# A change to a kernel

A Trainium2 kernel in raw Bass. Each change is traced through the code before it is run; then its result is given, and at the end why.

## The reference

~~~python
import numpy as np
import jax
import jax.numpy as jnp
def _softmax(x, axis=-1):
    return jax.nn.softmax(x, axis=axis)
def _gelu(x):
    return jax.nn.gelu(x, approximate=True)
def _silu(x):
    return jax.nn.silu(x)
def _sigmoid(x):
    return jax.nn.sigmoid(x)
def _layernorm(x, axis=-1, eps=1e-05):
    m = jnp.mean(x, axis=axis, keepdims=True)
    v = jnp.var(x, axis=axis, keepdims=True)
    return (x - m) / jnp.sqrt(v + eps)
def _scatter_add(tgt, idx, src, axis=0):
    return tgt.at[idx].add(src)
def _segment_sum(src, seg, n):
    return jax.ops.segment_sum(src, seg, n)
kernel_name = 'mk_cond_resid_d1_seqx_r8_a8d91d'
def setup_inputs(seed: int=0):
    np.random.seed(seed)
    _w = jnp.asarray
    def _rec_inputs():
        import jax
        import jax.numpy as jnp
        _rk = jax.random.key(seed)
        x = -0.000125 + 0.9999 * jax.random.normal(jax.random.fold_in(_rk, 1), (128, 32, 512), jnp.float32)
        _lenS = 32 - jax.random.randint(jax.random.fold_in(_rk, 7), (128,), 0, max(1, 32 // 4) + 1, jnp.int32)
        _lenS2 = 32 - jax.random.randint(jax.random.fold_in(_rk, 8), (128,), 0, max(1, 32 // 4) + 1, jnp.int32)
        itok_B_3_7 = jax.random.randint(jax.random.fold_in(_rk, 11), (128,), 3, 8, jnp.int32)
        return (x, itok_B_3_7)
    x, itok_B_3_7 = _rec_inputs()
    def _L0_cond_setup():
        import jax, jax.numpy as jnp
        import numpy as np
        MAX_LORAS, OUT, IN = (8, 512, 512)
        B, S = (4, 256)
        key = jax.random.key(seed)
        k1, k2, k3 = jax.random.split(key, 3)
        x = jax.random.normal(k1, (B, S, IN), dtype=jnp.float32)
        weight = jax.random.normal(k2, (MAX_LORAS, OUT, IN), dtype=jnp.float32) * 0.02
        adapter_ids = jax.random.randint(k3, (B,), 0, MAX_LORAS, dtype=jnp.int32)
        return {'x': x, 'weight': weight, 'adapter_ids': adapter_ids}
    _L0_cond_all = _L0_cond_setup()
    _L0_cond_in = {k: v for k, v in _L0_cond_all.items() if k in ('weight',)}
    del _L0_cond_all
    return {'x': x, 'itok_B_3_7': itok_B_3_7, 'L0_cond_weight': _L0_cond_in['weight']}
def reference(x, itok_B_3_7, L0_cond_weight):
    import jax
    import jax.numpy as jnp
    def _L0_cond_ref(x, weight, adapter_ids):
        import jax, jax.numpy as jnp
        import numpy as np
        MAX_LORAS, OUT, IN = (8, 512, 512)
        B, S = (4, 256)
        w = weight[adapter_ids]
        return jnp.einsum('bsi,boi->bso', x, w)
    x = x + _L0_cond_ref(x, L0_cond_weight, itok_B_3_7)
    return x
_drawn_inputs = setup_inputs
def setup_inputs(seed=0):
    import zlib
    import numpy as np
    out = dict(_drawn_inputs(seed))
    spreads = {}
    factors = {}
    for name, (base, spread) in spreads.items():
        noise = np.random.default_rng([zlib.crc32(name.encode()), seed]).standard_normal(out[name].shape)
        drawn = base * np.exp(spread * noise) if base else spread * noise
        out[name] = jnp.asarray(drawn.astype(out[name].dtype))
    for name, factor in factors.items():
        out[name] = (out[name] * factor).astype(out[name].dtype)
    return out
~~~

## The kernel

This version passes the check below. Lines that stand in the diff are not repeated here, as marked.

~~~python
from contextlib import ExitStack
import numpy as np
import concourse.bass as bass
from concourse import mybir
from concourse.alu_op_type import AluOpType as ALU
B, S, D, ADAPTERS = 128, 32, 512, 8
P = 128
SEQS = P // S
MIN_TILES = B // SEQS
MAX_TILES = (B + ADAPTERS * (SEQS - 1)) // SEQS
# ... lines 11 to 32 stand in the diff
        def sb(name, shape, dt):
            return ctx.enter_context(nc.sbuf_tensor(name, shape, dt))
        def ps(name, shape, dt):
            return ctx.enter_context(nc.psum_tensor(name, shape, dt))
        def sem(name):
            return ctx.enter_context(nc.semaphore(name))
        w_hi = sb("w_hi", [P, ADAPTERS, CHUNKS, D], f32r)
        w_lo = sb("w_lo", [P, ADAPTERS, CHUNKS, D], f32r)
        w_raw = [sb(f"w_raw{n}", [P, CHUNKS, D], f32) for n in range(W_BUFS)]
        x_raw = [sb(f"x_raw{n}", [P, SEQS, CHUNKS, S], f32) for n in range(X_BUFS)]
        xt_hi = [sb(f"xt_hi{n}", [P, CHUNKS, SEQS, S], f32r) for n in range(XT_BUFS)]
        xt_lo = [sb(f"xt_lo{n}", [P, CHUNKS, SEQS, S], f32r) for n in range(XT_BUFS)]
        out_tile = [sb(f"out_tile{n}", [P, D], f32) for n in range(OUT_BUFS)]
        row_of = sb("row_of", [P, MAX_TILES], i32)
        seq_of = sb("seq_of", [1, SLOTS], i32)
        spare = sb("spare", [1, TAIL_SLOTS], f32)
# ... lines 49 to 82 stand in the diff
        own_ready = sem("own_ready")
        counts_ready = sem("counts_ready")
        ranks_ready = sem("ranks_ready")
        slots_ready = sem("slots_ready")
        slots_summed = sem("slots_summed")
        seqs_ready = sem("seqs_ready")
        rows_ready = sem("rows_ready")
        tables_ready = sem("tables_ready")
        route_step = sem("route_step")
# ... lines 92 to 97 stand in the diff
        w_hi_ready = sem("w_hi_ready")
        w_lo_ready = sem("w_lo_ready")
# ... lines 100 to 112 stand in the diff
            else:
# ... lines 114 to 180 stand in the diff
            pool.wait_ge(identity_clean, 1)
# ... lines 182 to 188 stand in the diff
                    out=out_rows, out_offset=bass.IndirectOffsetOnAxis(ap=row_of[:, t:t + 1], axis=0),
# ... lines 190 to 202 stand in the diff
                if j >= W_BUFS:
# ... lines 204 to 253 stand in the diff
            def link(ins):
# ... lines 255 to 294 stand in the diff
                for c in range(chunks.start, chunks.stop):
                    wait_w_loaded(dve, j, c)
                nc.vector.tensor_tensor(diagonal, diagonal, identity[:, chunks, :], ALU.add).then_inc(w_plus_one, 1)
            def split_weight(j, c):
                dve.wait_ge(w_hi_ready, j * CHUNKS + c + 1)
                nc.vector.tensor_tensor(w_lo[:, j, c, :], w_raw[j % W_BUFS][:, c, :], w_hi[:, j, c, :].bitcast(f32),
                                        ALU.subtract).then_inc(w_lo_ready, 1)
            def split_x(t):
                dve.wait_ge(x_hi_ready, t + 1)
                nc.vector.tensor_tensor(xt_lo[t % XT_BUFS][:, :, :, :],
# ... lines 305 to 319 stand in the diff
                last = nc.vector.tensor_scalar(row_of[rows, :], by_place[rows, m, :], float(S),
# ... lines 321 to 371 stand in the diff
                    multiply(t, rank_of(t))
def kernel(**inputs):
    import concourse.bacc as bacc
    from concourse.bass_utils import run_bass_kernel_spmd
    x = np.asarray(inputs["x"])
    weight = np.asarray(inputs["L0_cond_weight"])
    x_t = np.zeros((B + 1, P, CHUNKS, S), x.dtype)
    x_t[:B] = x.reshape(B, S, CHUNKS, P).transpose(0, 3, 2, 1)
    w_t = np.ascontiguousarray(weight.reshape(ADAPTERS, D, CHUNKS, P).transpose(0, 3, 2, 1))
    arrays = {"in_x": x_t, "in_ids": np.ascontiguousarray(inputs["itok_B_3_7"]), "in_weight": w_t}
    nc = bacc.Bacc("TRN2", target_bir_lowering=False, num_devices=1)
    args = [nc.dram_tensor(name, a.shape, mybir.dt.from_np(a.dtype), kind="ExternalInput").ap()
            for name, a in arrays.items()]
    out = nc.dram_tensor("out", (B + TAIL_SLOTS, S, D), mybir.dt.float32, kind="ExternalOutput").ap()
    routed_adapter_kernel(nc, *args, out)
    result = run_bass_kernel_spmd(nc, [arrays], core_ids=[0])
    return np.asarray(result.results[0]["out"])[:B]
~~~

## The check

Each version is built for the chip and then run in the instruction-level simulator with its race detector on. The run must end, and the outputs must be finite and agree with the reference within bounds. A version can fail by a data race, a semaphore race, a deadlock, NaN or inf, wrong values, a read of memory that it has not written, or a refusal by the build. The simulator fills memory that was never written with NaN and refuses most reads of bytes that still belong to an earlier tile.

## Change 1, to the kernel above

~~~diff
--- before.py
+++ after.py
@@ -11,22 +11,28 @@
 SLOTS = SEQS * MAX_TILES
 CHUNKS = D // P
 X_BUFS = 6
-XT_BUFS = 3
+XT_BUFS = 4
 W_BUFS = 3
-OUT_BUFS = 4
-ROUND = MIN_TILES // ADAPTERS
-SP_STORES_FROM = MIN_TILES - ROUND
+OUT_BANKS = 4
+OUT_BUFS = 8
+LEAD = XT_BUFS - 1
+TAIL_FROM = 30
+PAIR = 2
 FIRST_SLOTS = 4 * SEQS
-WARM_UP = 30
+FIRST_ADAPTER = ADAPTERS - 1
+FIRST_KEY = 2048
+WARM = 2 * P
+WARM_UPS = (8, 5, 2, 28)
 NO_ROW = B * S
 NO_SEQ = B
-TAIL_SLOTS = SLOTS - SEQS * SP_STORES_FROM
+TAIL_SLOTS = SLOTS - SEQS * TAIL_FROM
 KEY = ADAPTERS
-MAX_KEY = MIN_TILES * KEY + ADAPTERS - 1
+MAX_KEY = B * KEY + ADAPTERS - 1 + FIRST_KEY
+IN_TABLE = "the table is written from slots that the program has counted itself, all below this bound"
 def routed_adapter_kernel(nc, x_t, ids, w_t, out):
     f32, f32r, bf16, i32 = (mybir.dt.float32, mybir.dt.float32r, mybir.dt.bfloat16, mybir.dt.int32)
     COPY = mybir.ActivationFunctionType.Copy
-    SP_ENGINE = mybir.EngineType.SP
+    SP_ENGINE, ACT_ENGINE = mybir.EngineType.SP, mybir.EngineType.Activation
     out_rows = out.rearrange("b s d -> (b s) d")
     ctx = ExitStack()
     with ctx:
@@ -49,34 +55,36 @@
         seq_to = sb("seq_to", [1, TAIL_SLOTS], i32)
         rank_of_tile = sb("rank_of_tile", [1, MAX_TILES], i32)
         tile_count = sb("tile_count", [1, 1], i32)
+        tail_count = sb("tail_count", [1, 1], i32)
         identity = sb("identity", [P, CHUNKS, P], f32)
         earlier = sb("earlier", [P, P], bf16)
-        ones = sb("ones", [P, P], bf16)
+        ones = sb("ones", [P, WARM], bf16)
+        eights = sb("eights", [P, P], bf16)
         adapter_no = sb("adapter_no", [P, ADAPTERS], f32)
-        slot_no = sb("slot_no", [P, SLOTS], f32)
+        key_base = sb("key_base", [1, ADAPTERS], bf16)
+        place_no = sb("place_no", [P, SLOTS], f32)
         seq_off = sb("seq_off", [P, P], bf16)
         row_in_seq = sb("row_in_seq", [P, 1], i32)
         row_base = sb("row_base", [P, 1], f32)
         ids_i = sb("ids_i", [P, 1], i32)
         is_own = sb("is_own", [P, ADAPTERS], bf16)
         tiles_i = sb("tiles_i", [P, ADAPTERS], i32)
-        key = sb("key", [P, ADAPTERS], f32)
         sorted_key = sb("sorted_key", [1, ADAPTERS], i32)
         masked = sb("masked", [P, ADAPTERS], f32)
         own_key = sb("own_key", [P, 1], f32)
         own_rank = sb("own_rank", [P, 1], f32)
         own_rank_b = sb("own_rank_b", [P, 1], bf16)
-        start_slot = sb("start_slot", [P, 1], f32)
-        slot = sb("slot", [P, 1], f32)
+        first_tile = sb("first_tile", [P, 1], f32)
+        place = sb("place", [P, 1], f32)
         in_slot = sb("in_slot", [P, SLOTS], bf16)
         tiles_f = sb("tiles_f", [1, 1], f32)
         warm = sb("warm", [1, 1], f32)
-        out_ps = [ps(f"out_ps{n}", [P, D], f32) for n in range(OUT_BUFS)]
-        count_ps = ps("count_ps", [P, 2, ADAPTERS], f32)
+        out_ps = [ps(f"out_ps{n}", [P, D], f32) for n in range(OUT_BANKS)]
+        count_ps = ps("count_ps", [P, 3, ADAPTERS], f32)
         slot_ps = ps("slot_ps", [P, SLOTS], f32)
         rank_ps = ps("rank_ps", [1, MAX_TILES], f32)
-        warm_ps = ps("warm_ps", [P, P], f32)
-        counts, earlier_own = count_ps[:, 0, :], count_ps[:, 1, :]
+        warm_ps = ps("warm_ps", [P, WARM], f32)
+        keys, counts, earlier_own = count_ps[:, 0, :], count_ps[:, 1, :], count_ps[:, 2, :]
         ids_loaded = sem("ids_loaded")
         constants_ready = sem("constants_ready")
         identity_clean = sem("identity_clean")
@@ -92,6 +100,7 @@
         x_loaded = [sem(f"x_loaded{n}") for n in range(X_BUFS)]
         w0_loaded = [sem(f"w0_loaded{c}") for c in range(CHUNKS)]
         w_loaded = [sem(f"w_loaded{n}") for n in range(W_BUFS)]
+        x0_half_ready = sem("x0_half_ready")
         x_hi_ready = sem("x_hi_ready")
         x_lo_ready = sem("x_lo_ready")
         w_plus_one = sem("w_plus_one")
@@ -100,13 +109,13 @@
         product_ready = sem("product_ready")
         out_copied = sem("out_copied")
         stored = [sem(f"stored{n}") for n in range(OUT_BUFS)]
-        tail_stored = [sem(f"tail_stored{n}") for n in range(OUT_BUFS)]
-        CONSTANTS = {"ones": 1, "adapter_no": 2, "earlier": 3, "slot_no": 4, "seq_off": 5, "row_in_seq": 6, "identity": 7}
+        tail_stored = sem("tail_stored")
+        all_stored = sem("all_stored")
+        CONSTANTS = {"ones": 1, "eights": 2, "adapter_no": 3, "key_base": 5, "earlier": 6, "place_no": 7, "seq_off": 8,
+                     "row_in_seq": 9, "identity": 10}
         def load_rank_0(eng, chunks):
-            a = eng.value_load(sorted_key[0:1, 0:1], min_val=0, max_val=MAX_KEY) & (KEY - 1)
             for c in chunks:
-                eng.dma_start(w_raw[0][:, c, :], w_t[bass.ds(a, 1), :, c, :].rearrange("a p o -> (a p) o")
-                              ).then_inc(w0_loaded[c], 16)
+                eng.dma_start(w_raw[0][:, c, :], w_t[FIRST_ADAPTER, :, c, :]).then_inc(w0_loaded[c], 16)
         def wait_w_loaded(eng, rank, c):
             if rank == 0:
                 eng.wait_ge(w0_loaded[c], 16)
@@ -114,67 +123,79 @@
                 loads_into_buffer = rank // W_BUFS + (rank % W_BUFS != 0)
                 eng.wait_ge(w_loaded[rank % W_BUFS], 16 * loads_into_buffer)
         def weight_steps(t):
-            rank, c = (t - 1) // CHUNKS + 1, (t - 1) % CHUNKS
-            return [(rank, c)] if 1 <= rank < ADAPTERS and t >= 1 else []
+            if t == 0:
+                return [(1, c) for c in range(CHUNKS)]
+            rank, c = (t - 1) // CHUNKS + 2, (t - 1) % CHUNKS
+            return [(rank, c)] if rank < ADAPTERS else []
+        def values_of(engine, table, columns, highest):
+            _, values = nc.values_load_multi_w_load_instructions(
+                table[0:1, columns], engines=[engine], min_val=0, max_val=highest,
+                skip_runtime_bounds_check_because=IN_TABLE)
+            return values
+        def load_x(eng, n, m, b):
+            eng.dma_start(x_raw[n][:, m, :, :], x_t[bass.ds(b, 1), :, :, :].rearrange("b p c r -> (b p) c r")
+                          ).then_inc(x_loaded[n], 16)
+        def store(eng, n, m, b):
+            eng.dma_start(out[bass.ds(b, 1), :, :].rearrange("b s d -> (b s) d"),
+                          out_tile[n][S * m:S * m + S, :]).then_inc(tail_stored, 16)
         def conditional(eng, t, tiles):
             return eng.If(tiles > t)
         block = ctx.enter_context(nc.Block())
         @block.sync
         def _(sp):
             sp.dma_start(ids_i[:, :], ids.rearrange("(b o) -> b o", o=1)).then_inc(ids_loaded, 16)
-            sp.wait_ge(ranks_ready, 1)
             load_rank_0(sp, (0, 1))
-            def seqs(table, t, highest):
-                _, values = nc.values_load_multi_w_load_instructions(
-                    table[0:1, SEQS * t:SEQS * t + SEQS], engines=[SP_ENGINE], min_val=0, max_val=highest)
-                return values
-            def load_x(t):
+            def load_tile(t, values):
                 n = t % X_BUFS
                 if t >= X_BUFS:
                     sp.wait_ge(x_lo_ready, t - X_BUFS + 1)
-                for m, b in enumerate(seqs(seq_of, t, NO_SEQ)):
-                    sp.dma_start(x_raw[n][:, m, :, :], x_t[bass.ds(b, 1), :, :, :].rearrange("b p c r -> (b p) c r")
-                                 ).then_inc(x_loaded[n], 16)
-            def store(t):
-                n = t % OUT_BUFS
-                values = seqs(seq_to, t - SP_STORES_FROM, B + TAIL_SLOTS - 1)
+                for m, b in enumerate(values):
+                    load_x(sp, n, m, b)
+            def load_pair(t):
+                values = values_of(SP_ENGINE, seq_of, slice(SEQS * t, SEQS * (t + PAIR)), NO_SEQ)
+                for i in range(PAIR):
+                    load_tile(t + i, values[SEQS * i:SEQS * i + SEQS])
+            sp.wait_ge(seqs_ready, 1)
+            first = values_of(SP_ENGINE, seq_of, slice(0, 2 * SEQS), NO_SEQ)
+            load_tile(0, first[0:2])
+            load_tile(1, first[SEQS:2 * SEQS])
+            load_pair(2)
+            sp.wait_ge(seqs_ready, 2)
+            for t in range(FIRST_SLOTS // SEQS, MIN_TILES, PAIR):
+                load_pair(t)
+            sp.wait_ge(tables_ready, 2)
+            tiles = sp.value_load(tile_count[0:1, 0:1], min_val=MIN_TILES, max_val=MAX_TILES)
+            for t in range(MIN_TILES, MAX_TILES):
+                with conditional(sp, t, tiles):
+                    load_tile(t, values_of(SP_ENGINE, seq_of, slice(SEQS * t, SEQS * t + SEQS), NO_SEQ))
+            def store_tile(t):
+                at = SEQS * (t - TAIL_FROM)
+                values = values_of(SP_ENGINE, seq_to, slice(at, at + 2), B + TAIL_SLOTS - 1)
                 sp.wait_ge(out_copied, t + 1)
                 for m, b in enumerate(values):
-                    sp.dma_start(out[bass.ds(b, 1), :, :].rearrange("b s d -> (b s) d"),
-                                 out_tile[n][S * m:S * m + S, :]).then_inc(tail_stored[n], 16)
-            sp.wait_ge(seqs_ready, 1)
-            for t in range(FIRST_SLOTS // SEQS):
-                load_x(t)
-            sp.wait_ge(seqs_ready, 2)
-            sp.wait_ge(tables_ready, 1)
-            for t in range(FIRST_SLOTS // SEQS, MIN_TILES):
-                load_x(t)
-            tiles = sp.value_load(tile_count[0:1, 0:1], min_val=MIN_TILES, max_val=MAX_TILES)
-            for t in range(SP_STORES_FROM, MAX_TILES):
-                if t + ROUND < MAX_TILES:
-                    with conditional(sp, t + ROUND, tiles):
-                        load_x(t + ROUND)
-                if t < MIN_TILES:
-                    store(t)
-                else:
-                    with conditional(sp, t, tiles):
-                        store(t)
-            for t in range(MIN_TILES - OUT_BUFS, MIN_TILES):
-                sp.wait_ge(tail_stored[t % OUT_BUFS], 16 * SEQS * ((t - SP_STORES_FROM) // OUT_BUFS + 1))
+                    store(sp, t % OUT_BUFS, m, b)
+            for t in range(TAIL_FROM, MIN_TILES):
+                store_tile(t)
             for t in range(MIN_TILES, MAX_TILES):
                 with conditional(sp, t, tiles):
-                    sp.wait_ge(tail_stored[t % OUT_BUFS], 16 * SEQS * ((t - SP_STORES_FROM) // OUT_BUFS + 1))
+                    store_tile(t)
+            tail_tiles = sp.value_load(tail_count[0:1, 0:1], min_val=MIN_TILES - TAIL_FROM, max_val=MAX_TILES - TAIL_FROM)
+            sp.wait_ge(tail_stored, tail_tiles * (16 * SEQS))
+            sp.sem_inc(all_stored, 1)
         @block.gpsimd
         def _(pool):
             def iota(out_, pattern, base, per_partition):
                 nc.gpsimd.iota(out_, pattern, base=base, channel_multiplier=per_partition,
                                allow_small_or_imprecise_dtypes=True).then_inc(constants_ready, 1)
             nc.gpsimd.memset(ones[:, :], 1.0).then_inc(constants_ready, 1)
+            nc.gpsimd.memset(eights[:, :], float(KEY)).then_inc(constants_ready, 1)
             iota(adapter_no[:, :], [[1, ADAPTERS]], 0, 0)
-            pool.wait_ge(constants_ready, CONSTANTS["ones"])
-            nc.gpsimd.affine_select(out=earlier[:, :], in_=ones[:, :], compare_op=ALU.is_ge, fill=0.0,
+            iota(key_base[:, :], [[1, ADAPTERS]], 0, 0)
+            pool.wait_ge(constants_ready, CONSTANTS["key_base"] - 1)
+            nc.gpsimd.memset(key_base[:, FIRST_ADAPTER:FIRST_ADAPTER + 1], float(FIRST_KEY)).then_inc(constants_ready, 1)
+            nc.gpsimd.affine_select(out=earlier[:, :], in_=ones[:, 0:P], compare_op=ALU.is_ge, fill=0.0,
                                     base=-1, pattern=[[1, P]], channel_multiplier=-1).then_inc(constants_ready, 1)
-            iota(slot_no[:, :], [[1, SLOTS]], 0, 0)
+            iota(place_no[:, :], [[1, SLOTS]], 0, 0)
             iota(seq_off[:, :], [[0, P]], -B, 1)
             nc.gpsimd.iota(row_in_seq[:, :], [[0, 1]], base=0, channel_multiplier=1).then_inc(constants_ready, 1)
             nc.gpsimd.memset(identity[:, :, :], 0.0).then_inc(identity_clean, 1)
@@ -182,7 +203,7 @@
             nc.gpsimd.affine_select(out=identity[:, :, :], in_=identity[:, :, :], compare_op=ALU.not_equal, fill=1.0,
                                     base=0, pattern=[[0, CHUNKS], [-1, P]], channel_multiplier=1).then_inc(constants_ready, 1)
             pool.wait_ge(rows_ready, 1)
-            for t in range(SP_STORES_FROM):
+            for t in range(TAIL_FROM):
                 n = t % OUT_BUFS
                 pool.wait_ge(out_copied, t + 1)
                 nc.gpsimd.indirect_dma_start(
@@ -190,13 +211,15 @@
                     in_=out_tile[n][:, :], in_offset=None,
                     bounds_check=NO_ROW - 1, oob_is_err=False).then_inc(stored[n], 16)
             for n in range(OUT_BUFS):
-                pool.wait_ge(stored[n], 16 * (SP_STORES_FROM // OUT_BUFS))
+                pool.wait_ge(stored[n], 16 * ((TAIL_FROM - 1 - n) // OUT_BUFS + 1))
         @block.scalar
         def _(act):
+            load_rank_0(act, (2, 3))
             act.wait_ge(constants_ready, CONSTANTS["ones"])
             nc.scalar.activation(warm[:, :], ones[0:1, 0:1], COPY)
-            act.wait_ge(ranks_ready, 1)
-            load_rank_0(act, (2, 3))
+            act.wait_ge(seqs_ready, 1)
+            for m, b in enumerate(values_of(ACT_ENGINE, seq_of, slice(2, SEQS), NO_SEQ)):
+                load_x(act, 0, m + 2, b)
             def load_rank(j):
                 n = j % W_BUFS
                 k = act.value_load(sorted_key[0:1, j:j + 1], min_val=0, max_val=MAX_KEY)
@@ -204,50 +227,64 @@
                     act.wait_ge(w_lo_ready, (j - W_BUFS) * CHUNKS + CHUNKS)
                 act.dma_start(w_raw[n][:, :, :], w_t[bass.ds(k & (KEY - 1), 1), :, :, :].rearrange("a p c o -> (a p) c o"),
                               cond=k >= KEY if j >= W_BUFS else None, max_dma_last_dim=4 * D).then_inc(w_loaded[n], 16)
+            def x_hi_part(t, chunks):
+                return nc.scalar.activation(xt_hi[t % XT_BUFS][:, chunks, :, :],
+                                            x_raw[t % X_BUFS][:, :, chunks, :].rearrange("p m c r -> p c m r"), COPY)
             def split_x(t):
                 act.wait_ge(x_loaded[t % X_BUFS], 16 * SEQS * (t // X_BUFS + 1))
                 if t >= XT_BUFS:
                     act.wait_ge(product_ready, t - XT_BUFS + 1)
-                nc.scalar.activation(xt_hi[t % XT_BUFS][:, :, :, :],
-                                     x_raw[t % X_BUFS][:, :, :, :].rearrange("p m c r -> p c m r"),
-                                     COPY).then_inc(x_hi_ready, 1)
+                if t == 0:
+                    x_hi_part(t, slice(0, CHUNKS // 2)).then_inc(x0_half_ready, 1)
+                    x_hi_part(t, slice(CHUNKS // 2, CHUNKS)).then_inc(x_hi_ready, 1)
+                else:
+                    x_hi_part(t, slice(0, CHUNKS)).then_inc(x_hi_ready, 1)
             def split_weight(j, c):
                 act.wait_ge(w_plus_one, j + CHUNKS if j else c + 1)
                 nc.scalar.activation(w_hi[:, j, c, :], w_raw[j % W_BUFS][:, c, :], COPY).then_inc(w_hi_ready, 1)
             def copy_out(t):
                 n = t % OUT_BUFS
                 act.wait_ge(product_ready, t + 1)
-                before = t - OUT_BUFS
-                if 0 <= before < SP_STORES_FROM:
-                    act.wait_ge(stored[n], 16 * (before // OUT_BUFS + 1))
-                elif before >= SP_STORES_FROM:
-                    act.wait_ge(tail_stored[n], 16 * SEQS * ((before - SP_STORES_FROM) // OUT_BUFS + 1))
-                nc.scalar.activation(out_tile[n][:, :], out_ps[n][:, :], COPY).then_inc(out_copied, 1)
+                if t >= OUT_BUFS:
+                    act.wait_ge(stored[n], 16 * (t // OUT_BUFS))
+                nc.scalar.activation(out_tile[n][:, :], out_ps[t % OUT_BANKS][:, :], COPY).then_inc(out_copied, 1)
+            def copy_out_and_store(t):
+                at = SEQS * (t - TAIL_FROM)
+                values = values_of(ACT_ENGINE, seq_to, slice(at + 2, at + SEQS), B + TAIL_SLOTS - 1)
+                copy_out(t)
+                act.wait_ge(out_copied, t + 1)
+                for m, b in enumerate(values):
+                    store(act, t % OUT_BUFS, m + 2, b)
             split_weight(0, 0)
             split_weight(0, 1)
+            split_weight(0, 2)
             split_x(0)
-            split_weight(0, 2)
             split_weight(0, 3)
+            act.wait_ge(ranks_ready, 1)
             load_rank(1)
             split_x(1)
+            split_x(2)
             load_rank(2)
-            for t in range(MIN_TILES - 2):
-                split_x(t + 2)
+            for t in range(MIN_TILES - LEAD):
+                split_x(t + LEAD)
                 for j, c in weight_steps(t):
                     split_weight(j, c)
                 copy_out(t)
-                if t % ROUND == 0 and t // ROUND + 2 < ADAPTERS and t:
-                    load_rank(t // ROUND + 2)
+                if t % CHUNKS == 1 and t // CHUNKS + W_BUFS < ADAPTERS:
+                    load_rank(t // CHUNKS + W_BUFS)
+            act.wait_ge(tables_ready, 2)
             tiles = act.value_load(tile_count[0:1, 0:1], min_val=MIN_TILES, max_val=MAX_TILES)
-            for t in range(MIN_TILES - 2, MAX_TILES):
-                if t + 2 < MAX_TILES:
-                    with conditional(act, t + 2, tiles):
-                        split_x(t + 2)
-                if t < MIN_TILES:
+            for t in range(MIN_TILES - LEAD, MAX_TILES):
+                if t + LEAD < MAX_TILES:
+                    with conditional(act, t + LEAD, tiles):
+                        split_x(t + LEAD)
+                if t < TAIL_FROM:
                     copy_out(t)
+                elif t < MIN_TILES:
+                    copy_out_and_store(t)
                 else:
                     with conditional(act, t, tiles):
-                        copy_out(t)
+                        copy_out_and_store(t)
         @block.vector
         def _(dve):
             steps = [0]
@@ -255,40 +292,34 @@
                 steps[0] += 1
                 ins.then_inc(route_step, 1)
                 dve.wait_ge(route_step, steps[0])
+            first, rest = slice(0, FIRST_SLOTS), slice(FIRST_SLOTS, SLOTS)
             dve.wait_ge(constants_ready, CONSTANTS["row_in_seq"])
             link(nc.vector.tensor_scalar(row_in_seq[:, :], row_in_seq[:, :], S - 1, None, ALU.bitwise_and))
             link(nc.vector.tensor_scalar(row_base[:, :], row_in_seq[:, :], float(NO_ROW), None, ALU.add))
+            link(nc.vector.tensor_scalar(place_no[:, :], place_no[:, :], 1.0 / SEQS, None, ALU.mult))
             dve.wait_ge(ids_loaded, 16)
             nc.vector.tensor_scalar(is_own[:, :], adapter_no[:, :], ids_i[:, 0:1], None, ALU.is_equal).then_inc(own_ready, 1)
             dve.wait_ge(counts_ready, 1)
-            link(nc.vector.tensor_scalar(tiles_i[:, :], counts, 1.0 / SEQS, 0.375, ALU.mult, ALU.add))
-            link(nc.vector.scalar_tensor_tensor(out=key[:, :], in0=tiles_i[:, :], scalar=float(KEY),
-                                                in1=adapter_no[:, :], op0=ALU.mult, op1=ALU.add))
-            nc.vector.max(sorted_key[0:1, :], key[0:1, :]).then_inc(ranks_ready, 1)
-            link(nc.vector.tensor_tensor_reduce(out=masked[:, :], in0=key[:, :], in1=is_own[:, :], scale=1.0,
-                                                scalar=0.0, op0=ALU.mult, op1=ALU.add, accum_out=own_key[:, 0:1]))
-            link(nc.vector.tensor_scalar(masked[:, :], key[:, :], own_key[:, 0:1], None, ALU.is_gt))
-            link(nc.vector.tensor_tensor_reduce(out=key[:, :], in0=masked[:, :], in1=tiles_i[:, :], scale=float(SEQS),
-                                                scalar=0.0, op0=ALU.mult, op1=ALU.add, accum_out=start_slot[:, 0:1]))
-            link(nc.vector.tensor_tensor_reduce(out=key[:, :], in0=earlier_own, in1=is_own[:, :], scale=1.0,
-                                                scalar=start_slot[:, 0:1], op0=ALU.mult, op1=ALU.add,
-                                                accum_out=slot[:, 0:1]))
-            nc.vector.tensor_scalar(in_slot[:, :], slot_no[:, :], slot[:, 0:1], None, ALU.is_equal).then_inc(slots_ready, 1)
+            nc.vector.tensor_tensor_reduce(out=masked[:, :], in0=keys, in1=is_own[:, :], scale=1.0,
+                                           scalar=0.0, op0=ALU.mult, op1=ALU.add, accum_out=own_key[:, 0:1]
+                                           ).then_inc(route_step, 1)
+            nc.vector.tensor_scalar(tiles_i[:, :], counts, 1.0 / SEQS, 0.375, ALU.mult, ALU.add).then_inc(route_step, 1)
+            steps[0] += 2
+            dve.wait_ge(route_step, steps[0])
+            link(nc.vector.scalar_tensor_tensor(out=masked[:, :], in0=keys, scalar=own_key[:, 0:1], in1=tiles_i[:, :],
+                                                op0=ALU.is_gt, op1=ALU.mult, accum_out=first_tile[:, 0:1]))
+            link(nc.vector.tensor_tensor_reduce(out=masked[:, :], in0=earlier_own, in1=is_own[:, :], scale=1.0 / SEQS,
+                                                scalar=first_tile[:, 0:1], op0=ALU.mult, op1=ALU.add,
+                                                accum_out=place[:, 0:1]))
+            for columns in (first, rest):
+                nc.vector.tensor_scalar(in_slot[:, columns], place_no[:, columns], place[:, 0:1], None,
+                                        ALU.is_equal).then_inc(slots_ready, 1)
+            dve.wait_ge(slots_summed, 1)
+            nc.vector.tensor_scalar(seq_of[0:1, first], slot_ps[0:1, first], float(NO_SEQ), None,
+                                    ALU.add).then_inc(seqs_ready, 1)
+            link(nc.vector.tensor_scalar(masked[:, :], keys, own_key[:, 0:1], None, ALU.is_gt))
             link(nc.vector.tensor_reduce(out=own_rank[:, :], in_=masked[:, :], axis=mybir.AxisListType.X, op=ALU.add))
             nc.vector.tensor_copy(own_rank_b[:, :], own_rank[:, :]).then_inc(slots_ready, 1)
-            dve.wait_ge(slots_summed, 1)
-            for columns in (slice(0, FIRST_SLOTS), slice(FIRST_SLOTS, SLOTS)):
-                nc.vector.tensor_scalar(seq_of[0:1, columns], slot_ps[0:1, columns], float(NO_SEQ), None,
-                                        ALU.add).then_inc(seqs_ready, 1)
-            tail = slice(SLOTS - TAIL_SLOTS, SLOTS)
-            link(nc.vector.scalar_tensor_tensor(out=spare[0:1, :], in0=slot_ps[0:1, tail], scalar=0.0,
-                                                in1=slot_no[0:1, 0:TAIL_SLOTS], op0=ALU.is_ge, op1=ALU.mult))
-            link(nc.vector.scalar_tensor_tensor(out=seq_to[0:1, :], in0=slot_ps[0:1, tail], scalar=float(B),
-                                                in1=spare[0:1, :], op0=ALU.add, op1=ALU.add))
-            link(nc.vector.tensor_reduce(out=tiles_f[0:1, :], in_=tiles_i[0:1, :], axis=mybir.AxisListType.X, op=ALU.add))
-            nc.vector.tensor_copy(tile_count[0:1, :], tiles_f[0:1, :]).then_inc(tables_ready, 1)
-            dve.wait_ge(slots_summed, 2)
-            nc.vector.tensor_copy(rank_of_tile[0:1, :], rank_ps[0:1, :]).then_inc(tables_ready, 1)
             def add_one(j, chunks):
                 diagonal = w_raw[j % W_BUFS][:, :, :].rearrange("p c (k o) -> p (c k) o", o=P)[
                     :, chunks.start * (CHUNKS + 1):(chunks.stop - 1) * (CHUNKS + 1) + 1:CHUNKS + 1, :]
@@ -305,15 +336,17 @@
                                         x_raw[t % X_BUFS][:, :, :, :].rearrange("p m c r -> p c m r"),
                                         xt_hi[t % XT_BUFS][:, :, :, :].bitcast(f32), ALU.subtract).then_inc(x_lo_ready, 1)
             dve.wait_ge(constants_ready, CONSTANTS["identity"])
-            add_one(0, slice(0, 1))
-            add_one(0, slice(1, 2))
+            for c in range(CHUNKS):
+                add_one(0, slice(c, c + 1))
+            dve.wait_ge(slots_summed, 3)
+            nc.vector.tensor_copy(rank_of_tile[0:1, :], rank_ps[0:1, :]).then_inc(tables_ready, 1)
             split_weight(0, 0)
+            nc.vector.max(sorted_key[0:1, :], count_ps[0:1, 0, :]).then_inc(ranks_ready, 1)
+            split_weight(0, 1)
+            split_weight(0, 2)
             split_x(0)
-            add_one(0, slice(2, 3))
-            split_weight(0, 1)
-            add_one(0, slice(3, 4))
-            split_weight(0, 2)
             split_weight(0, 3)
+            nc.vector.tensor_scalar(seq_of[0:1, rest], slot_ps[0:1, rest], float(NO_SEQ), None, ALU.add).then_inc(seqs_ready, 1)
             by_place = slot_ps[:, :].rearrange("p (t m) -> p m t", m=SEQS)
             for m in range(SEQS):
                 rows = slice(S * m, S * m + S)
@@ -321,51 +354,80 @@
                                                row_base[rows, 0:1], ALU.mult, ALU.add)
             last.then_inc(rows_ready, 1)
             split_x(1)
-            for t in range(MIN_TILES - 2):
-                split_x(t + 2)
+            tail = slice(SLOTS - TAIL_SLOTS, SLOTS)
+            link(nc.vector.scalar_tensor_tensor(out=spare[0:1, :], in0=slot_ps[0:1, tail], scalar=0.0,
+                                                in1=place_no[0:1, 0:TAIL_SLOTS], op0=ALU.is_ge, op1=ALU.mult))
+            link(nc.vector.tensor_scalar(spare[0:1, :], spare[0:1, :], float(SEQS), float(B), ALU.mult, ALU.add))
+            link(nc.vector.tensor_tensor(seq_to[0:1, :], slot_ps[0:1, tail], spare[0:1, :], ALU.add))
+            link(nc.vector.tensor_reduce(out=tiles_f[0:1, :], in_=tiles_i[0:1, :], axis=mybir.AxisListType.X, op=ALU.add))
+            link(nc.vector.tensor_scalar(tail_count[0:1, :], tiles_f[0:1, :], -float(TAIL_FROM), None, ALU.add))
+            nc.vector.tensor_copy(tile_count[0:1, :], tiles_f[0:1, :]).then_inc(tables_ready, 1)
+            split_x(2)
+            for t in range(MIN_TILES - LEAD):
+                split_x(t + LEAD)
                 for j, c in weight_steps(t):
                     if c == 0:
                         add_one(j, slice(0, CHUNKS))
                     split_weight(j, c)
+            dve.wait_ge(tables_ready, 2)
             tiles = dve.value_load(tile_count[0:1, 0:1], min_val=MIN_TILES, max_val=MAX_TILES)
             for t in range(MIN_TILES, MAX_TILES):
                 with conditional(dve, t, tiles):
                     split_x(t)
         @block.tensor
         def _(pe):
+            def keep_warm(count):
+                for _ in range(count):
+                    nc.tensor.matmul(warm_ps[:, :], ones[:, 0:P], ones[:, :], start=True, stop=True)
+            pe.wait_ge(constants_ready, CONSTANTS["ones"])
+            keep_warm(WARM_UPS[0])
             pe.wait_ge(constants_ready, CONSTANTS["earlier"])
+            nc.tensor.matmul(keys, ones[0:1, 0:P], key_base[:, :], start=True, stop=False)
             pe.wait_ge(own_ready, 1)
-            nc.tensor.matmul(counts, ones[:, :], is_own[:, :], start=True, stop=True)
+            nc.tensor.matmul(keys, eights[:, :], is_own[:, :], start=False, stop=True)
+            nc.tensor.matmul(counts, ones[:, 0:P], is_own[:, :], start=True, stop=True)
             nc.tensor.matmul(earlier_own, earlier[:, :], is_own[:, :], start=True, stop=True).then_inc(counts_ready, 1)
+            keep_warm(WARM_UPS[1])
             pe.wait_ge(constants_ready, CONSTANTS["seq_off"])
-            pe.wait_ge(slots_ready, 1)
-            nc.tensor.matmul(slot_ps[:, :], seq_off[:, :], in_slot[:, :], start=True, stop=True).then_inc(slots_summed, 1)
-            pe.wait_ge(slots_ready, 2)
+            for n, columns in enumerate((slice(0, FIRST_SLOTS), slice(FIRST_SLOTS, SLOTS))):
+                pe.wait_ge(slots_ready, n + 1)
+                nc.tensor.matmul(slot_ps[:, columns], seq_off[:, :], in_slot[:, columns], start=True, stop=True
+                                 ).then_inc(slots_summed, 1)
+            keep_warm(WARM_UPS[2])
+            pe.wait_ge(slots_ready, 3)
             nc.tensor.matmul(rank_ps[0:1, :], own_rank_b[:, :], in_slot[:, :].rearrange("b (t m) -> b m t", m=SEQS)[:, 0, :],
                              start=True, stop=True).then_inc(slots_summed, 1)
-            for _ in range(WARM_UP):
-                nc.tensor.matmul(warm_ps[:, :], ones[:, :], earlier[:, :], start=True, stop=True)
+            keep_warm(WARM_UPS[3])
             def multiply(t, rank):
-                n, k = t % OUT_BUFS, t % XT_BUFS
-                pe.wait_ge(x_lo_ready, t + 1)
-                if t >= OUT_BUFS:
-                    pe.wait_ge(out_copied, t - OUT_BUFS + 1)
+                n, k = t % OUT_BANKS, t % XT_BUFS
+                def product(c, left, right, start, stop):
+                    return nc.tensor.matmul(out_ps[n][:, :], left[k][:, c, :, :].rearrange("p m r -> p (m r)"),
+                                            right[:, bass.ds(rank, 1), c, :].rearrange("p a o -> p (a o)"),
+                                            start=start, stop=stop)
+                if t >= OUT_BANKS:
+                    pe.wait_ge(out_copied, t - OUT_BANKS + 1)
                 if t:
                     pe.wait_ge(w_lo_ready, rank * CHUNKS + CHUNKS)
+                    pe.wait_ge(x_hi_ready, t + 1)
                 for c in range(CHUNKS):
                     if t == 0:
-                        pe.wait_ge(w_lo_ready, c + 1)
-                    for i, (left, right) in enumerate(((xt_hi, w_hi), (xt_hi, w_lo), (xt_lo, w_hi))):
-                        last = nc.tensor.matmul(out_ps[n][:, :], left[k][:, c, :, :].rearrange("p m r -> p (m r)"),
-                                                right[:, bass.ds(rank, 1), c, :].rearrange("p a o -> p (a o)"),
-                                                start=(c == 0 and i == 0), stop=(c == CHUNKS - 1 and i == 2))
+                        pe.wait_ge(w_lo_ready, rank * CHUNKS + (c + 1))
+                        if c == 0:
+                            pe.wait_ge(x0_half_ready, 1)
+                        elif c == CHUNKS // 2:
+                            pe.wait_ge(x_hi_ready, 1)
+                    product(c, xt_hi, w_hi, c == 0, False)
+                    product(c, xt_hi, w_lo, False, False)
+                pe.wait_ge(x_lo_ready, t + 1)
+                for c in range(CHUNKS):
+                    last = product(c, xt_lo, w_hi, False, c == CHUNKS - 1)
                 last.then_inc(product_ready, 1)
             def rank_of(t):
                 return pe.value_load(rank_of_tile[0:1, t:t + 1], min_val=0, max_val=ADAPTERS - 1)
-            multiply(0, 0)
+            pe.wait_ge(tables_ready, 1)
+            for t in range(MIN_TILES):
+                multiply(t, rank_of(t))
             pe.wait_ge(tables_ready, 2)
-            for t in range(1, MIN_TILES):
-                multiply(t, rank_of(t))
             tiles = pe.value_load(tile_count[0:1, 0:1], min_val=MIN_TILES, max_val=MAX_TILES)
             for t in range(MIN_TILES, MAX_TILES):
                 with conditional(pe, t, tiles):
~~~

### Trace

1. Hunks, in order.
   - Constants: XT_BUFS 4, OUT_BANKS 4, OUT_BUFS 8, LEAD 3, TAIL_FROM 30, FIRST_KEY 2048; TAIL_SLOTS becomes 152-120=32.
   - Buffers: `eights`, `key_base`, `place_no`, `tail_count` are added; `count_ps` grows to three regions, `warm_ps` to 256 columns.
   - Semaphores: `x0_half_ready`, one `tail_stored`, `all_stored`; CONSTANTS is renumbered.
   - SP: pair loads, tail stores for m=0,1, a dynamic final wait.
   - Pool: new constants; indirect stores for tiles 0 to 29.
   - ACT: half of tile 0's x loads, halved x split, tail stores for m=2,3, new weight schedule.
   - DVE: routing reordered, `in_slot` made in two parts, `seq_of` in two parts.
   - PE: keys by matmul, `slot_ps` by two matmuls, high products before low products.

2. PSUM space. Four `out_ps` banks of 2048 B plus count (96 B), slot (608 B), rank (152 B) and warm (1024 B) make eight tensors. Eight banks suffice even at one tensor per bank.

3. Pool constants. Increments run ones 1, eights 2, adapter_no 3, key_base iota 4; then `pool.wait_ge(constants_ready, CONSTANTS["key_base"] - 1)` waits for 4. The memset of column 7 makes 5, followed by earlier 6, place_no 7, seq_off 8, row_in_seq 9, identity 10. These match the dictionary, and PE waits for 6 before it reads `key_base`.

4. Keys. The first matmul has K=1 and writes a, or 2048 for adapter 7. The second adds 8*count with `start=False`. Does another start clear the bits in between? None does: `counts` and `earlier_own` start afterwards, and neither accumulates. Other keys reach at most 1030, so adapter 7 is always rank 0. Its key masked with 7 gives 0, but rank 0 loads `FIRST_ADAPTER` directly, so the bad mask is never used. 2048 is exact in bf16.

5. Routing arithmetic. The count terms give ceil(count/4): 1 gives 0.625 and rounds to 1, 4 gives 1.375 and rounds to 1, 5 gives 1.625 and rounds to 2. `place = first_tile + earlier/4` is exact in quarters and `place_no` is slot/4. DVE waits for both increments before using `own_key` and `tiles_i`. Whether `accum_out` of `scalar_tensor_tensor` sums is not printed; summing is what the use needs.

6. `slot_ps` in two parts. DVE writes `in_slot[:, columns]` for columns 0:16 (slots_ready 1), then for 16:152 (slots_ready 2). It then runs `dve.wait_ge(slots_summed, 1)` and reads `slot_ps[0:1, first]`. PE waits for slots_ready 1, writes `slot_ps[:, 0:16]` (slots_summed 1), waits for slots_ready 2 and writes `slot_ps[:, 16:152]` (slots_summed 2). Does anything order DVE's read against PE's second write? PE's second write needs only slots_ready 2, which DVE gives before its read. DVE's read needs only slots_summed 1, which PE gives before its second write. No edge joins the two in either direction.

7. Bytes and bank of that pair. The read covers bytes 0 to 63 of partition 0; the write covers bytes 64 to 607 on all 128 partitions. The bytes are disjoint, but `slot_ps` is one 608 B tensor in one bank, and both accesses touch quadrant 0. The Trainium skill's page "PSUM — Partial Sum Buffer" states that a TensorE write and a VectorE read on one bank and quadrant at once raise `PSUM_COLLISION`, even at disjoint columns, and that the hardware does not arbitrate. Timing does not separate them: the 16-column matmul is short beside DVE's 136-element compare. That compare's end therefore releases PE's second matmul just as DVE reaches its read. In the old code one matmul filled the bank before `slots_summed` reached 1, with no later write to it.

8. Other `slot_ps` reads. The table ops for `rest`, `by_place` and tail follow `dve.wait_ge(slots_summed, 3)`, so both matmuls have ended. Rank and warm matmuls write other tensors. `count_ps` gets no write after counts_ready.

9. x path. Tile 0 gets two DMAs from SP and two from ACT, making x_loaded[0]=64, as waited. SP loads tiles 0 to 3 from slots 0:16 after seqs_ready 1; tiles 4 to 31 follow seqs_ready 2. Tile 6 waits for x_lo_ready 1 and tile 37 for 32. ACT's x split for tile 4 waits for product_ready 1, the reader of xt buffer 0. PE waits for `x0_half_ready` at c=0 and `x_hi_ready` at c=2.

10. Weights. Rank 1 splits at t=0, rank 2 at t=1..4, rank 3 at 5..8, rank 7 at 21..24. Loads: rank 3 at t=1 waits for w_lo_ready 4, rank 4 at t=5 for 8, rank 7 at t=17 for 20, already split at t=9..12. Could PE need a rank too early and stall? Ids are 3 to 7 over 128 sequences, about six tiles per adapter, so rank 2 starts near t=12, after its split. That closes for inputs of this kind.

11. Output. `copy_out(8)` waits for stored[0] 16; `copy_out(37)` waits for stored[5] 64, from tiles 5, 13, 21, 29. Pool's final waits give 64 for n=5 and 48 for n=6. Tail tiles 30 to 37 use buffers 6, 7, 0..5 once each, so none awaits a tail store. Each tail tile adds 4*16 to `tail_stored`, and SP waits for tail_tiles*64 in total. No intermediate value is used.

12. Tables. rank_of_tile makes tables_ready 1; `seq_to`, `tail_count` and tile_count precede 2. SP, ACT and DVE wait for 2 before `tile_count`, and PE waits for 1 before ranks. `seq_to` for an unused slot is idx+128, at most 159, inside 160 sequences.

13. Weighing. The waits elsewhere close, with no cycle found and correct values on paper. What remains open is step 6: an unordered DVE read and PE write in one bank and quadrant, nearly simultaneous on the natural schedule. The expected first failure is a race report of the PSUM-bank kind; the doubt is whether the detector judges by bank or by bytes.

Verdict before the run: it fails with a data race (chance of passing: 35 in 100).

### Result

The version failed with a data race.

~~~text
PsumBankConflict: PSUM bank conflict (core 0): DVE READ(slot_ps) and the earlier PE WRITE(slot_ps) both use PSUM bank 5, partitions 0-31, and nothing orders them: the earlier instruction is PE instruction #19 and engine DVE is only synchronized with PE instructions through #18.
Prior Instruction I-2446 :  PE Matmult wait:S[slots_ready]>=2 out=[dt.float32@slot_ps_set+16:[[152, 128], [1, 136]]] in=[dt.bfloat16@in_slot_set+16:[[152, 128], [1, 136]], dt.bfloat16@seq_off_set:[[128, 128], [1, 128]]] start_tensor_calc=True stop_tensor_calc=True tile_size=(128, 128) tile_position=(0, 0)  update:S[slots_summed]++1
Current Instruction I-2178 : DVE TensorScalarPtr wait:S[slots_summed]>=1 out=[dt.int32@seq_of_set:[[152, 1], [1, 16]]] in=[dt.float32@slot_ps_set:[[152, 1], [1, 16]], 128] op0=AluOpType.add reverse0=False op1=AluOpType.bypass reverse1=False apply_transpose=False is_tensor_scalar_addr=False is_scalar_tensor_tensor=False is_tensor_tensor_scan=False negate_second_output=False  update:S[seqs_ready]++1
~~~

## Trying a fix

Step 6 found this fault. PE instruction #19, waiting for slots_ready 2, writes slot_ps columns 16 to 151 in bank 5; DVE's read of columns 0 to 15 waits only for slots_summed 1, covered by #18. Waiting for 2 covers both matmuls.

~~~diff
--- before.py
+++ after.py
@@ -315,5 +315,5 @@
                 nc.vector.tensor_scalar(in_slot[:, columns], place_no[:, columns], place[:, 0:1], None,
                                         ALU.is_equal).then_inc(slots_ready, 1)
-            dve.wait_ge(slots_summed, 1)
+            dve.wait_ge(slots_summed, 2)
             nc.vector.tensor_scalar(seq_of[0:1, first], slot_ps[0:1, first], float(NO_SEQ), None,
                                     ALU.add).then_inc(seqs_ready, 1)
~~~

DVE has already given slots_ready 2 before this wait, so PE reaches its second matmul and no cycle forms. The third slots_summed increment needs slots_ready 3, given after the wait. Later reads of slot_ps follow both writes. No buffer or count changes. The remaining doubt is a fault the first report hid: the sum in accum_out of scalar_tensor_tensor, or a tail wait with a register count. Chance of passing: 80 in 100.

The patched version passed the check.

The run confirms that waiting for `slots_summed` 2 removes the report and that no second fault was hidden on the simulated run; the patched version was not run on a chip. The patch cures the fault. It gives up the early read: `seq_of[0:1, first]` now waits for the 136-column matmul too. A wait on `seqs_ready` 1 in PE before that matmul would keep the read early and delay the write instead; that variant was not run.

## Why change 1 failed

The rule that decides the case is the one in step 7, from the Trainium skill's page "PSUM — Partial Sum Buffer": two engines must be ordered by bank and quadrant. Before the change a single matmul filled `slot_ps` ahead of `dve.wait_ge(slots_summed, 1)`, and no later write to it followed.

On a chip a read that meets the write mostly gets wrong data, so the failing version's result would be at risk whenever the two overlap (not run).

The trace in hindsight. The real cause was reached in steps 6 and 7. The open doubt of step 13, "by bank or by bytes", is settled: the detector reported disjoint columns of one bank.

Step 7's "just as DVE reaches its read" is a guess at timing, which the finding did not need. Step 5 assumes that `accum_out` sums and that the conversion to integer rounds to nearest; neither is printed, and the pass of the patched version agrees with both. Step 10 rests on typical inputs.

To carry over. When one matmul into a PSUM tensor is split so that another engine can read the first part early, check that the read is ordered against the later matmul by bank and quadrant. Disjoint columns do not separate them; different banks or different quadrants do. The same holds for any two of TensorE, VectorE and ScalarE on one bank and quadrant, two reads included.
